# A change to a kernel

A Trainium2 kernel in raw Bass. Each change is traced through the code before it is run; then its result is given, and at the end why.

## The inputs

From the reference program:

~~~python
kernel_name = 'mk_gnn_resnorm_d2_gnn_r32_5546b2'
~~~

The reference program's inputs, by name, type and shape:

~~~text
x: float32 [3125, 128]
src: int32 [53125]
dst: int32 [53125]
edge_type_8: int32 [53125]
L0_gnn_W_w: float32 [8, 128, 128]
L0_gnn_W_al: float32 [8, 128, 128]
L0_gnn_W_ar: float32 [8, 128, 128]
L0_gnn_W_res: float32 [128, 128]
L0_gnn_b_res: float32 [128]
L1_gnn_W1: float32 [128, 128]
L1_gnn_b1: float32 [128]
L1_gnn_g1: float32 [128]
L1_gnn_be1: float32 [128]
L1_gnn_W2: float32 [128, 128]
L1_gnn_b2: float32 [128]
L1_gnn_g2: float32 [128]
L1_gnn_be2: float32 [128]
L1_gnn_W3: float32 [128, 128]
L1_gnn_b3: float32 [128]
~~~

## The kernel

This version passes the check below. Parts that the changes do not touch are left out, as marked.

~~~python
import concourse.bass as bass
from concourse import mybir
from contextlib import ExitStack, contextmanager
import numpy as np
F32 = mybir.dt.float32
F16 = mybir.dt.float16
I32 = mybir.dt.int32
ALU = mybir.AluOpType
ACT = mybir.ActivationFunctionType
AX = mybir.AxisListType
P = 128
N = 3125
F = 128
E = 53125
T = 8
EPS = 1e-5
NB = (N + P - 1) // P
LAST = N - (NB - 1) * P
NPAD = NB * P
KT = (E + P - 1) // P
KG = KT + NB + 1
EB = 4
ER = KT // EB
EW = EB * P
# ... lines 25 to 27 left out
DW = NCH * CH
NOWHERE = 4095
RING = 4
ROUNDS = (NB - 1) // RING
TB = E // N
MARGIN = 5
GW = 16
GB = P // GW
NG = DW // GW
GH = NG // 2
GR = 32
GROWS = 12
GE = GR * GROWS
GT = GE // P
# ... lines 42 to 61 stand in the diff
        k = EB * p + b
        j, i = k // TB, k % TB
        low = i < MARGIN
        base = P * (j - low)
# ... lines 66 to 77 stand in the diff
    def step(self, ins):
        self.n += 1
        ins.then_inc(self.sem, 1)
        self.eng.wait_ge(self.sem, self.at + self.n)
    @contextmanager
    def rounds(self, first, last, per):
        n0 = self.n
        with self.eng.Fori(first, last) as i:
            self.at = (i - first) * per if first else i * per
            yield i
# ... lines 88 to 94 stand in the diff
            return ctx.enter_context(nc.sbuf_tensor(name, shape, dt))
        def sem(name):
            return ctx.enter_context(nc.semaphore(name))
# ... lines 98 to 100 left out
        y_dram = nc.dram_tensor("y_rows", (NPAD, F), F32, kind="Internal").ap()
        x1_dram = nc.dram_tensor("x1_rows", (NPAD, F), F32, kind="Internal").ap()
        packed = nc.dram_tensor("packed_edges", (CROWS, GR), I32, kind="Internal").ap()
        ident = sb("ident", [P, P], F32)
        ident16 = sb("ident16", [P, P], F16)
        ones = sb("ones", [P, P], F32)
        eps = sb("eps", [P, 1], F32)
        iota16 = sb("iota16", [P, KW], F16)
        Wc = sb("Wc", [P, 3, F], F32)
        cols = sb("cols", [P, 7], F32)
        scl = sb("scl", [P, 16], F32)
        row_col = sb("row_col", [P, TB * NB], I32)
        rel_col = sb("rel_col", [P, KT], F32)
        lo_col = sb("lo_col", [P, GT, NG], F16)
        key_col = sb("key_col", [P, GT, NG], F16)
        disC = sb("disC", [P, NB], F32)
        dcc = sb("dcc", [P, NB], F32)
        small = sb("small", [P, 24], F32)
# ... lines 119 to 132 left out
        S = R[:, 0:NPAD]
        disB = R[:, NPAD:2 * NPAD]
        ghl = R[:, 0:TB * 130].bitcast(F16).rearrange("p (t w) -> p t w", w=260)
        at = TB * 130
# ... lines 137 to 143 left out
        def early(n, dt=F32, parts=P):
            a = taken[0]
            taken[0] += n
            assert taken[0] * 2 <= NB * DW
            return Aflat[0:parts, 2 * a:2 * (a + n)].bitcast(dt)
# ... lines 149 to 157 stand in the diff
        e_f = early(4 * EW).rearrange("p (a e) -> p a e", a=4)
        e_tmp = early(EW)
        e_pack = early(EW, I32)
        d_next = early(1)
        n_next = early(2, I32)
        cnt = early(NTHR)
        g_idx = early(2 * GROWS, I32).rearrange("p (h m) -> p h m", h=2)
        g_e = early(2 * GE, I32)
# ... lines 166 to 179 stand in the diff
        onehot_ = early(2 * DW)
        onehot = onehot_.rearrange("p (a d) -> p a d", a=2)
        onehot16 = onehot_.bitcast(F16).rearrange("p (a d) -> p a d", a=4)
# ... lines 183 to 186 left out
        acc = ctx.enter_context(nc.psum_tensor("acc", [P, NCH, 512], F32))
        pst = ctx.enter_context(nc.psum_tensor("pst", [P, 4, P], F32))
        s_const = sem("s_const")
        s_w = sem("s_w")
        s_w1 = sem("s_w1")
        s_e = sem("s_e")
        s_xa = [sem(f"s_xa{h}") for h in range(2)]
        s_ef = sem("s_ef")
        s_et = sem("s_et")
        s_idx = sem("s_idx")
        s_pack = sem("s_pack")
        s_packed = sem("s_packed")
        s_cnt = sem("s_cnt")
        s_off = sem("s_off")
        s_gidx = sem("s_gidx")
        s_gf = sem("s_gf")
        s_gk = sem("s_gk")
        s_gt = sem("s_gt")
        s_gc = sem("s_gc")
        s_viol = sem("s_viol")
        s_vsum = sem("s_vsum")
# ... lines 208 to 221 stand in the diff
        def blk(c):
            return bass.ds(c * P, P)
        def over_blocks(eng, body):
            with eng.Fori(0, ROUNDS) as i:
                for b in range(RING):
                    body(i * RING + b, i, b)
# ... lines 228 to 238 stand in the diff
        g_ga = [sem(f"g_ga{b}") for b in range(2)]
        g_mm = sem("g_mm")
# ... lines 241 to 265 left out
        def agg_pool(pool, q):
            name, k = stages[q]
            rows = table_rows if name == "l0" else y_dram
# ... lines 269 to 276 left out
        def agg_dve(dve, q):
            name, k = stages[q]
            def tiles(i):
                for b in range(2):
                    if name != "deg":
                        if base_g[q] or not isinstance(i, int):
                            dve.wait_ge(g_ga[b], 16 * (base_g[q] // 2) + i * 16)
                        col = row_col if name == "l0" else src_col
# ... lines 285 to 316 left out
        def general_sp(sp):
            for b in range(RING):
                sp.sem_inc(g_st[b], 16)
            def residual(first, l0):
                def body(c, i, b):
                    sp.wait_ge(g_used, first + c + 1)
                    rows = LAST if isinstance(c, int) else P
# ... lines 324 to 329 left out
            def result(stage, dram):
                def body(c, i, b):
                    sp.wait_ge(g_blk, NB * stage + c + 1)
                    rows = LAST if dram is out and isinstance(c, int) else P
                    sp.dma_start(dram[bass.ds(c * P, rows), :], ob[0:rows, b, :]).then_inc(g_st[b], 16)
                return body
            agg_done(sp, 0)
            for first, stage, l0, dram in ((0, 0, True, x1_dram), (NB, 5, False, out)):
                load, put = residual(first, l0), result(stage, dram)
                if stage:
                    for j in range(4):
                        over_blocks(sp, result(j + 1, y_dram))
                    for b in range(RING):
                        sp.wait_ge(g_st[b], 16 * 5 * rounds_of(b) + 16)
                sp.wait_ge(g_used, RING + first)
# ... lines 345 to 347 left out
                over_blocks(sp, both)
            for b in range(RING):
# ... lines 350 to 355 stand in the diff
            nc.gpsimd.iota(iota, pattern=[[1, DW]], base=0, channel_multiplier=0,
                           allow_small_or_imprecise_dtypes=True).then_inc(g_const, 1)
            agg_pool(pool, 1)
            for j in range(4):
                for b in range(RING):
                    pool.wait_ge(g_st[b], 16 * (j + 2) * rounds_of(b) + 16)
                agg_pool(pool, 2 + j)
        def general_act(act):
# ... lines 364 to 367 left out
            def copy_block(stage, func, bias=None, scale=None):
                def body(c, i, b):
                    act.wait_ge(g_tr, NB * stage + c + 1)
                    act.sem_inc(s_pass, 1)
# ... lines 372 to 385 left out
            first = copy_block(1, ACT.Copy)
# ... lines 387 to 419 left out
            first = copy_block(6, ACT.Identity, cols[:, 6:7], 1.0)
# ... lines 421 to 426 left out
        def general_dve(dve):
# ... lines 428 to 433 stand in the diff
            nc.vector.reciprocal(gB, gB).then_inc(g_dis, 1)
            def dis_block(c, i, b):
                dve.wait_ge(g_tr, RING + c + 1)
                nc.vector.tensor_copy(disC[:, bass.ds(c, 1)], pst[:, b % 2, 0:1]).then_inc(g_blk2, 1)
            over_blocks(dve, dis_block)
            agg_dve(dve, 1)
            def norm(c, nv):
                vq.step(nc.vector.bn_stats(bst[:, 0, :], w3t))
                dve.sem_inc(s_pass, 1)
# ... lines 443 to 488 left out
            def fin_block(c, i, b):
                dve.wait_ge(g_tr, RING + NB * 6 + c + 1)
                dve.wait_ge(g_res[b], 32 * rounds_of(b) + 16 * i + 16)
                vq.step(nc.vector.tensor_tensor(w3t, pst[:, b % 2, :], xs[:, b, :], ALU.add))
                dve.sem_inc(g_used, 1)
                norm(c, nvar)
                write_out(c, b, 16 * (5 * rounds_of(b) + i) + 16, NB * 5)
            with vq.rounds(0, ROUNDS, RING * 3) as i:
                for b in range(RING):
# ... lines 498 to 503 stand in the diff
            def dis_block(c, i, b):
                pe.wait_ge(g_hb, c + 1)
                pe.wait_ge(g_blk2, c + 1)
                nc.tensor.transpose(pst[:, b % 2, :], hb[:, b, :], ident[:]).then_inc(g_tr, 1)
# ... lines 508 to 510 left out
            def l0_block(c, i, b):
                pe.wait_ge(g_hb, NB + c + 1)
                nc.tensor.transpose(pst[:, b % 2, :], hb[:, b, :], ident[:]).then_inc(g_tr, 1)
                pe.wait_ge(g_blk, c + 1)
                nc.tensor.transpose(pst[:, 2 + b % 2, :], ob[:, b, :], ident[:]).then_inc(g_tr2, 1)
# ... lines 516 to 525 left out
            def fin_block(c, i, b):
                pe.wait_ge(g_hb, NB * 6 + c + 1)
                pe.wait_ge(g_blk, NB * 5 + c)
                nc.tensor.transpose(pst[:, b % 2, :], hb[:, b, :], ident[:]).then_inc(g_tr, 1)
            over_blocks(pe, fin_block)
        def batch_norm(vq, j):
            vq.step(nc.vector.reciprocal(sd[:, 1:2], sd[:, 0:1]))
# ... lines 533 to 541 stand in the diff
            vq.step(nc.vector.reciprocal(scl[:, at:at + n], scl[:, 8 + at:8 + at + n]))
        k_start = sem("k_start")
        k_ix = sem("k_ix")
# ... lines 545 to 612 left out
        def bank(b):
            return b if isinstance(b, int) else bass.ds(b, 1)
        def quick_pool(pool):
            pool.wait_ge(s_idx, 1)
            def gathers(j, first, last):
                for q in range(len(batches(last))):
# ... lines 619 to 621 left out
                    pool.sem_inc(s_pass, 1)
                    a, e = tiles_of(last, q)
                    for i in range(a, e):
                        pool.indirect_dma_start(out=ghl[:, i, 0:2 * F], out_offset=None, in_=table_rows[:, :],
                                                in_offset=bass.IndirectOffsetOnAxis(ap=islot_q[:, i:i + 1], axis=0)
                                                ).then_inc(k_ld[q], 16)
# ... lines 628 to 635 stand in the diff
                sp.dma_start(xs1[0:rows], x[bass.ds(m * P, rows), :]).then_inc(k_ldm, 16)
                sp.dma_start(rs1, res_dram[blk(m), :]).then_inc(k_ldm, 16)
            def store(m):
                sp.wait_ge(k_ob, m + 1)
                sp.dma_start(x1_dram[blk(m), :], ob1).then_inc(k_x1s, 16)
# ... lines 641 to 651 left out
            for g in range(NGR):
# ... lines 653 to 656 left out
                else:
                    sp.dma_start(out[g * 512:N, :], of[0:LAST, g % 2, 0:F]).then_inc(k_out[g % 2], 16)
# ... lines 659 to 668 stand in the diff
                nc.scalar.activation(w2t, w1t, ACT.Exp).then_inc(k_ex, 1)
            def finish_roots(m):
                act.wait_ge(k_var, m + 1)
                nc.scalar.activation(sd[:, 0:1], mv[:, 0, 1:2], ACT.Sqrt, bias=eps[:], scale=1.0)
                nc.scalar.activation(sd[:, 1:2], small[:, 20:21], ACT.Sqrt).then_inc(k_sq, 1)
            def finish_turn(m):
                act.wait_ge(k_tx, m + 1)
                nc.scalar.copy(hb1, acc[:, 4, 0:F]).then_inc(k_hbx, 1)
            def finish_y(m):
                act.wait_ge(k_y, m + 1)
                act.sem_inc(s_pass, 1)
# ... lines 680 to 709 left out
            for q in range(4):
# ... lines 711 to 713 left out
                def high(g, blocks):
                    act.wait_ge(k_jd, NJ * q + g + 1)
                    act.sem_inc(s_pass, 1)
                    for k, n in enumerate(blocks):
                        v = nc.scalar.activation(Yhl[:, bass.ds(n, 1), 0:F], pst[:, k:k + 1, :], ACT.Copy,
                                                 scale=dcc[:, bass.ds(n, 1)])
                    v.then_inc(k_jh, 1)
# ... lines 721 to 776 left out
        def quick_dve(dve, vq):
# ... lines 778 to 853 left out
            for q in range(4):
# ... lines 855 to 866 left out
                else:
                    if q == 3:
# ... lines 869 to 871 left out
                        vq.step(magnitude(wabs[:], Wc[:, 2, :]))
# ... lines 873 to 879 stand in the diff
                        for k, n in enumerate(blocks):
                            v = stt(Yhl[:, bass.ds(n, 1), F:2 * F].rearrange("p a f -> p (a f)"), pst[:, k, :],
                                    dcc[:, bass.ds(n, 1)], Yhl[:, bass.ds(n, 1), 0:F].rearrange("p a f -> p (a f)"),
                                    ALU.mult, ALU.subtract)
                        v.then_inc(k_jf, 1)
# ... lines 885 to 921 left out
            def rows(g):
# ... lines 923 to 950 left out
        def quick_pe(pe):
# ... lines 952 to 1006 left out
            for q in range(4):
# ... lines 1008 to 1020 left out
                def add(s):
# ... lines 1022 to 1070 left out
                    turn_rows(c - 2)
            for g in range(NCH - 2, NGR):
# ... lines 1073 to 1085 stand in the diff
                at = (1, 0, 2)[j]
                sp.dma_start(e_int[0:ER - 1, at, :], v[0:full].rearrange("(p e) -> p e", e=EW)).then_inc(s_e, 16)
# ... lines 1088 to 1115 stand in the diff
            with sp.Else():
                general_sp(sp)
        @block.gpsimd
        def _(pool):
# ... lines 1120 to 1123 left out
            nc.gpsimd.memset(x_all[:, NB - 1, :], 0.0).then_inc(s_const, 1)
            nc.gpsimd.memset(ident[:], 0.0).then_inc(s_const, 1)
            pool.wait_ge(s_const, 2)
            nc.gpsimd.affine_select(out=ident[:], in_=ident[:], compare_op=ALU.not_equal, fill=1.0, base=0,
                                    pattern=[[-1, P]], channel_multiplier=1).then_inc(s_const, 1)
            nc.gpsimd.memset(ones[:], 1.0)
# ... lines 1130 to 1136 stand in the diff
            nc.gpsimd.memset(src_col[:, KG - 1:KG], 0)
            nc.gpsimd.memset(dst_col[:, KG - 1:KG], float(NOWHERE))
            nc.gpsimd.memset(row_col[:, KT:], 0)
            nc.gpsimd.iota(iota16[:], pattern=[[1, KW]], base=0, channel_multiplier=0,
                           allow_small_or_imprecise_dtypes=True).then_inc(s_const, 1)
            pool.wait_ge(s_gidx, 1)
            pool.wait_ge(s_packed, 32)
            for h in range(2):
                for m in range(GROWS):
                    at = h * GE + m * GR
# ... lines 1147 to 1154 stand in the diff
            with pool.Else():
                general_pool(pool)
        @block.scalar
        def _(act):
            act.dma_start(Ww.rearrange("k (t f) -> k t f", t=T), W_w.rearrange("t k f -> k t f")).then_inc(s_w, 16)
            half = NB // 2
            act.wait_ge(s_const, 1)
            act.dma_start(x_all[:, half:NB - 1, :],
                          x[half * P:(NB - 1) * P, :].rearrange("(c p) f -> p c f", p=P)).then_inc(s_xa[1], 16)
            act.dma_start(x_all[0:LAST, NB - 1, :], x[(NB - 1) * P:N, :]).then_inc(s_xa[1], 16)
# ... lines 1165 to 1201 stand in the diff
            bad = unsorted(act)
            with act.If(bad == 0):
# ... lines 1204 to 1206 left out
        def stt(*a, **k):
            return nc.vector.scalar_tensor_tensor(*a, **k)
        def magnitude(o, i):
            return nc.vector.tensor_scalar(o.bitcast(I32), i.bitcast(I32), 0x7FFFFFFF, None, ALU.bitwise_and)
        @block.vector
        def _(dve):
            vq = Chain(dve, s_vq)
            d, n = e_int[0:ER, 1, :], e_int[0:ER, 0, :]
            ef = e_f[0:ER]
            tmp = e_tmp[0:ER]
            base = cst[0:ER, 8 + NTHR:8 + NTHR + EB]
            top = cst[0:ER, 8 + NTHR + EB:8 + NTHR + 2 * EB]
            def per_tile(v):
                return v.unsqueeze(2).to_broadcast([ER, EB, P])
            def as_tiles(v):
                return v.rearrange("p (b e) -> p b e", b=EB)
            half = NB // 2
# ... lines 1224 to 1282 stand in the diff
            vq.step(nc.vector.tensor_scalar(vall[0:GH, 6:8], small[0:GH, 0:2], float(GE), None, ALU.is_gt))
            vq.step(stt(tmp[:, 0:EW - 1], ef[:, 1, 0:EW - 1], 0.0, ef[:, 1, 1:EW], ALU.add, ALU.is_gt,
                        accum_out=vall[0:ER, 0:1]))
            low(c + 1, 1)
            nc.vector.tensor_tensor(vall[0:ER, 1:2], ef[:, 1, EW - 1:EW], d_next[0:ER], ALU.is_gt)
            nc.vector.tensor_copy(vall[0:ER, 2:3], cnt[0:ER, 0:1])
# ... lines 1289 to 1336 stand in the diff
            with dve.Else():
                general_dve(dve)
# ... lines 1339 to 1357 stand in the diff
                    pe.wait_ge(s_xTs, c)
# ... lines 1359 to 1403 stand in the diff
                                                src_[0:GH, h * GE + e * P:h * GE + (e + 1) * P], ident[0:GH, 0:GH])
# ... lines 1405 to 1414 left out
def kernel(**inputs):
# ... lines 1416 to 1420 left out
    arrays, args = {}, []
    for name in _INS:
        a = _np.ascontiguousarray(inputs[name])
        arrays[f"in_{name}_dram"] = a
        args.append(nc.dram_tensor(f"in_{name}_dram", a.shape, _mybir.dt.from_np(a.dtype), kind="ExternalInput").ap())
# ... lines 1426 to 1431 stand in the diff
    return r.results[0]["out_0_dram"]
~~~

## The check

Each version is built for the chip and then run in the instruction-level simulator with its race detector on. The run must end, and the outputs must be finite and agree with the reference within bounds. A version can fail by a data race, a semaphore race, a deadlock, NaN or inf, wrong values, a read of memory that it has not written, or a refusal by the build. The simulator fills memory that was never written with NaN and refuses most reads of bytes that still belong to an earlier tile.

## Change 1, to the kernel above

~~~diff
--- before.py
+++ after.py
@@ -42,20 +42,25 @@
 KW = NB * GW
 CROWS = (KT * P + GE) // GR
 NTHR = 9
+GCODE = 1 << 16
+KCODE = 1 << 7
+PAD_EDGE = (NOWHERE // GW) * GCODE
+TR = 3
+TROUNDS = (NB - 1) // TR
 BATCH = [(0, 5), (5, 9), (9, 13), (13, 17)]
 OHS = 6
 AHS = 4
 S1 = 17
 S2 = 21
 def constants():
-    c = np.zeros((P, 8 + NTHR + 3 * EB + (NTHR + 1) * (NG + 1)), np.float32)
+    c = np.zeros((P, 8 + NTHR + 2 * EB), np.float32)
     p = np.arange(ER)
     gb = (p * EW * N) // (E * GW) - 3
     c[:ER, 0] = EW
     c[ER - 1, 0] = ETAIL
     c[:LAST, 3] = 1
     for h in range(2):
-        c[:GH, 1 + h] = GW * (GH * h + np.arange(GH))
+        c[:GH, 1 + h] = GCODE * (GH * h + np.arange(GH))
     for m in range(NTHR):
         c[:ER, 8 + m] = GW * (gb + m)
     for b in range(EB):
@@ -66,12 +71,15 @@
         width = np.where(low | (i >= TB - MARGIN), 2 * P, P)
         c[:ER, 8 + NTHR + b] = base
         c[:ER, 8 + NTHR + EB + b] = np.where(j == NB - 1, NOWHERE, base + width - 1)
-    at = 8 + NTHR + 3 * EB
+    return c
+def window_masks():
+    gb = (np.arange(ER) * EW * N) // (E * GW) - 3
     g = np.arange(NG + 1)
-    for m in range(NTHR):
-        c[:ER, at + m * (NG + 1):at + (m + 1) * (NG + 1)] = g[None] == (gb + m)[:, None]
-    c[:ER, at + NTHR * (NG + 1):] = g[None] >= (gb + NTHR)[:, None]
-    return c
+    m = np.zeros((ER, NTHR + 1, NG + 1), np.float16)
+    for k in range(NTHR):
+        m[:, k] = g[None] == (gb + k)[:, None]
+    m[:, NTHR] = g[None] >= (gb + NTHR)[:, None]
+    return m.reshape(ER, -1)
 class Chain:
     def __init__(self, eng, sem):
         self.eng, self.sem, self.n, self.at = eng, sem, 0, 0
@@ -88,7 +96,7 @@
         assert self.n - n0 == per, (self.n - n0, per)
         self.n = n0 + (last - first) * per
         self.at = 0
-def build(nc, x, src, dst, etype, W_w, W_res, b_res, W1, b1, g1, be1, W2, b2, g2, be2, W3, b3, const, out):
+def build(nc, x, src, dst, etype, W_w, W_res, b_res, W1, b1, g1, be1, W2, b2, g2, be2, W3, b3, const, masks, out):
     ctx = ExitStack()
     with ctx:
         def sb(name, shape, dt):
@@ -149,9 +157,11 @@
         Ww = early(T * F)
         Wres = early(F)
         bres = early(F)
-        Wmax = early(F)
-        wtmp = early(F)
-        cst = early(8 + NTHR + 3 * EB + (NTHR + 1) * (NG + 1))
+        bounds = early(1 + F)
+        wtmp = early(3 * F)
+        cst = early(8 + NTHR + 2 * EB)
+        mask16 = early((NTHR + 1) * (NG + 1) // 2)[0:ER].bitcast(F16)
+        cnt16 = early((NTHR + 1) // 2)[0:ER].bitcast(F16)
         x_all = early(NB * F).rearrange("p (c f) -> p c f", f=F)
         g_m = early(GROWS, I32)
         e_int = early(3 * EW, I32).rearrange("p (a e) -> p a e", a=3)
@@ -166,14 +176,16 @@
         g_t = early(2 * GE, I32)
         g_a = early(2 * GE)
         g_b = early(2 * GE)
-        g_c = early(2 * GE)
+        g_w = early(2 * GE, I32)
+        t_src = early(EW, I32)
+        t_dst = early(EW, I32)
         off_i = early(6, I32)
         src_col = early(KG, I32)
         dst_col = early(KG)
         xs = early(RING * F).rearrange("p (a f) -> p a f", f=F)
         hb = early(RING * F).rearrange("p (a f) -> p a f", f=F)
-        trow = early(RING * T * F).bitcast(F16).rearrange("p (a t f) -> p a t f", a=RING, t=T)
-        rrow = early(RING * F).rearrange("p (a f) -> p a f", a=RING)
+        trow = early(TR * T * F).bitcast(F16).rearrange("p (a t f) -> p a t f", a=TR, t=T)
+        rrow = early(TR * F).rearrange("p (a f) -> p a f", a=TR)
         rs = early(RING * F).rearrange("p (a f) -> p a f", f=F)
         ob = early(RING * F).rearrange("p (a f) -> p a f", f=F)
         iota = early(DW)
@@ -208,14 +220,14 @@
         s_flag = sem("s_flag")
         s_bnd = sem("s_bnd")
         s_bnp = sem("s_bnp")
-        s_xin = [sem(f"s_xin{b}") for b in range(RING)]
+        s_xin = [sem(f"s_xin{b}") for b in range(TR)]
         s_scl = sem("s_scl")
         s_xt = sem("s_xt")
         s_xTs = sem("s_xTs")
         s_mm1 = sem("s_mm1")
         s_thi = sem("s_thi")
         s_tlo = sem("s_tlo")
-        s_tw = [sem(f"s_tw{b}") for b in range(RING)]
+        s_tw = [sem(f"s_tw{b}") for b in range(TR)]
         s_vq = sem("s_vq")
         s_pass = sem("s_pass")
         block = ctx.enter_context(nc.Block())
@@ -228,11 +240,15 @@
             body(NB - 1, ROUNDS, 0)
         def rounds_of(b):
             return ROUNDS + (b == 0)
+        def table_stored(b):
+            return 32 * (TROUNDS + (b == 0)) + 32
         def chunk(c):
             return bass.ds(c * CH, CH)
         def unsorted(eng):
             eng.wait_ge(s_flag, 1)
             return eng.value_load(flag[0:1, 0:1], min_val=0, max_val=1)
+        g_et = sem("g_et")
+        g_col = sem("g_col")
         g_const = sem("g_const")
         g_isl = sem("g_isl")
         g_oh = sem("g_oh")
@@ -350,6 +366,7 @@
                 sp.wait_ge(g_st[b], 16 * 6 * rounds_of(b) + 16)
         def general_pool(pool):
             pool.wait_ge(s_idx, 1)
+            pool.wait_ge(g_col, 1)
             nc.gpsimd.memset(zero, 0.0)
             nc.gpsimd.memset(gB, 1.0)
             nc.gpsimd.memset(gS, 0.0)
@@ -428,6 +445,11 @@
             vq = Chain(dve, g_vq)
             dve.sem_inc(g_used, RING)
             dve.sem_inc(g_blk2, 1)
+            dve.wait_ge(g_et, 1)
+            for j, col in enumerate((src_col, dst_col)):
+                v = nc.vector.tensor_copy(col[:, 0:KT].rearrange("q (p b) -> q b p", b=EB),
+                                          acc[:, j, 0:KT].rearrange("q (b p) -> q b p", b=EB))
+            v.then_inc(g_col, 1)
             dve.wait_ge(g_const, 1)
             agg_dve(dve, 0)
             dve.wait_ge(g_drain, NCH)
@@ -498,6 +520,12 @@
                     fin_block(i * RING + b, i, b)
             fin_block(NB - 1, ROUNDS, 0)
         def general_pe(pe):
+            for j in range(2):
+                for b in range(EB):
+                    m = nc.tensor.transpose(acc[:, j, b * ER:(b + 1) * ER], e_f[0:ER, j, b * P:(b + 1) * P],
+                                            ident[0:ER, 0:ER])
+            m.then_inc(g_et, 1)
+            pe.wait_ge(g_col, 1)
             pe.wait_ge(g_const, 1)
             agg_pe(pe, 0)
             pe.sem_inc(g_tr, RING)
@@ -533,9 +561,11 @@
             vq.step(nc.vector.tensor_tensor(gs[:, 0:1], sd[:, 1:2], cols[:, 3 * j + 1:3 * j + 2], ALU.mult))
             vq.step(nc.vector.tensor_tensor(sd[:, 1:2], mv[:, 0, 0:1], gs[:, 0:1], ALU.mult))
             return nc.vector.tensor_tensor(gs[:, 1:2], cols[:, 3 * j + 2:3 * j + 3], sd[:, 1:2], ALU.subtract)
-        def nc_scale(vq, rows, at, n):
+        def power_scale(vq, rows, at, n, times=None):
             b = small[:, 12:12 + n]
             vq.step(nc.vector.reduce_max(b, rows, axis=AX.X))
+            if times is not None:
+                vq.step(nc.vector.tensor_scalar(b, b, times, None, ALU.mult))
             vq.step(nc.vector.tensor_scalar(b, b, 1e-30, None, ALU.max))
             vq.step(nc.vector.tensor_scalar(b.bitcast(I32), b.bitcast(I32), 0x7F800000, None, ALU.bitwise_and))
             vq.step(nc.vector.tensor_scalar(scl[:, 8 + at:8 + at + n], b, 2.0 ** -14, None, ALU.mult))
@@ -628,8 +658,8 @@
             over_rounds(pool, gathers)
         def quick_sp(sp):
             sp.sem_inc(k_x1s, 16)
-            for b in range(RING):
-                sp.wait_ge(s_tw[b], 32 * rounds_of(b) + 32)
+            for b in range(TR):
+                sp.wait_ge(s_tw[b], table_stored(b))
             def load(m):
                 sp.wait_ge(k_used, m + 1)
                 rows = LAST if isinstance(m, int) and m == NB - 1 else P
@@ -659,10 +689,11 @@
             for b in range(2):
                 sp.wait_ge(k_out[b], 16 * ((NGR + 1 - b) // 2))
         def quick_act(act):
+            act.wait_ge(s_idx, 1)
             for a, e in BATCH:
                 nc.scalar.copy(islot_q[:, a:e], row_col[:, a:e]).then_inc(k_ix, 1)
-            for b in range(RING):
-                act.wait_ge(s_tw[b], 32 * rounds_of(b) + 32)
+            for b in range(TR):
+                act.wait_ge(s_tw[b], table_stored(b))
             act.wait_ge(k_start, 1)
             def finish_exp(m):
                 act.wait_ge(k_z, m + 1)
@@ -873,7 +904,7 @@
                         nc.vector.tensor_scalar(wabs[:], wabs[:], small[:, 16:17], 1.01, ALU.mult,
                                                 ALU.mult).then_inc(k_mx, 1)
                         dve.wait_ge(k_mx, 2)
-                        nc_scale(vq, pst[:, 3:4, :], 4, 1)
+                        power_scale(vq, pst[:, 3:4, :], 4, 1)
                     nc.vector.tensor_scalar(dcc[:], disC[:], scl[:, q + 1:q + 2], None, ALU.mult).then_inc(k_dcc, 1)
                     def low(g, blocks):
                         dve.wait_ge(k_jh, NJ * (q - 1) + g + 1)
@@ -1073,13 +1104,16 @@
                 turn_rows(g)
         @block.sync
         def _(sp):
-            for b in range(RING):
+            for b in range(TR):
                 sp.sem_inc(s_tw[b], 32)
             half = NB // 2
             def load_x(c, count, b):
                 rows = LAST if isinstance(c, int) and c == NB - 1 else P
                 sp.dma_start(xs[0:rows, b, :], x[bass.ds(c * P, rows), :]).then_inc(s_xin[b], 16)
+            load_x(0, 0, 0)
             sp.dma_start(x_all[:, 0:half, :], x[0:half * P, :].rearrange("(c p) f -> p c f", p=P)).then_inc(s_xa[0], 16)
+            for b in range(1, TR):
+                load_x(b, 0, b)
             sp.wait_ge(s_const, 1)
             full = (ER - 1) * EW
             for j, v in enumerate((dst, src, etype)):
@@ -1088,28 +1122,30 @@
                 sp.dma_start(e_int[ER - 1:ER, at, 0:ETAIL], v[full:E].rearrange("(a e) -> a e", a=1)).then_inc(s_e, 16)
             sp.dma_start(n_next[0:ER - 2, :], dst[EW:full].rearrange("(p e) -> p e", e=EW)[:, 0:2]).then_inc(s_e, 16)
             sp.dma_start(n_next[ER - 2:ER - 1, :], dst[full:full + 2].rearrange("(p e) -> p e", e=2)).then_inc(s_e, 16)
-            for b in range(RING):
-                load_x(b, 0, b)
-            sp.wait_ge(s_pack, 1)
-            rows = KT * P // GR
-            sp.dma_start(packed[0:rows, :].rearrange("(p r) e -> p (r e)", r=EW // GR), e_pack[0:ER, :]).then_inc(s_packed, 16)
-            sp.dma_start(packed[rows:CROWS, :], g_t[0:CROWS - rows, 0:GR]).then_inc(s_packed, 16)
             def store(c, i, b):
                 sp.wait_ge(s_thi, c + 1)
                 sp.dma_start(res_dram[blk(c), :], rrow[:, b, :]).then_inc(s_tw[b], 16)
                 sp.wait_ge(s_tlo, c + 1)
                 sp.dma_start(table[blk(c), :], trow[:, b, :, :].rearrange("p t f -> p (t f)")).then_inc(s_tw[b], 16)
-            with sp.Fori(0, ROUNDS - 1) as i:
-                for b in range(RING):
-                    sp.wait_ge(s_xTs, i * RING + b + 1)
-                    load_x((i + 1) * RING + b, i + 1, b)
-                    store(i * RING + b, i, b)
-            for b in range(RING):
+            def in_and_out(first, last):
+                with sp.Fori(first, last) as i:
+                    for b in range(TR):
+                        sp.wait_ge(s_xTs, i * TR + b + 1)
+                        load_x((i + 1) * TR + b, i + 1, b)
+                        store(i * TR + b, i, b)
+            in_and_out(0, 2)
+            sp.wait_ge(s_const, 4)
+            sp.wait_ge(s_pack, 1)
+            rows = KT * P // GR
+            sp.dma_start(packed[0:rows, :].rearrange("(p r) e -> p (r e)", r=EW // GR), e_pack[0:ER, :]).then_inc(s_packed, 16)
+            sp.dma_start(packed[rows:CROWS, :], g_t[0:CROWS - rows, 0:GR]).then_inc(s_packed, 16)
+            in_and_out(2, TROUNDS - 1)
+            for b in range(TR):
                 if b == 0:
-                    sp.wait_ge(s_xTs, NB - RING)
-                    load_x(NB - 1, ROUNDS, 0)
-                store((ROUNDS - 1) * RING + b, ROUNDS - 1, b)
-            store(NB - 1, ROUNDS, 0)
+                    sp.wait_ge(s_xTs, NB - TR)
+                    load_x(NB - 1, TROUNDS, 0)
+                store((TROUNDS - 1) * TR + b, TROUNDS - 1, b)
+            store(NB - 1, TROUNDS, 0)
             bad = unsorted(sp)
             with sp.If(bad == 0):
                 quick_sp(sp)
@@ -1130,7 +1166,7 @@
             nc.gpsimd.memset(eps[:], EPS)
             nc.gpsimd.memset(vall[:], 0.0)
             nc.gpsimd.iota(g_m, pattern=[[1, GROWS]], base=0, channel_multiplier=0)
-            nc.gpsimd.memset(g_t[:], NOWHERE * 4096)
+            nc.gpsimd.memset(g_t[:], PAD_EDGE)
             nc.gpsimd.iota(src_col[:, KT:KT + NB], pattern=[[P, NB]], base=0, channel_multiplier=1)
             nc.gpsimd.iota(dst_col[:, KT:KT + NB], pattern=[[P, NB]], base=0, channel_multiplier=1,
                            allow_small_or_imprecise_dtypes=True)
@@ -1147,8 +1183,8 @@
                     pool.indirect_dma_start(out=g_e[0:GH, at:at + GR], out_offset=None, in_=packed[:, :],
                                             in_offset=bass.IndirectOffsetOnAxis(ap=g_idx[0:GH, h, m:m + 1], axis=0)
                                             ).then_inc(s_gf, 16)
-            for b in range(RING):
-                pool.wait_ge(s_tw[b], 32 * rounds_of(b) + 32)
+            for b in range(TR):
+                pool.wait_ge(s_tw[b], table_stored(b))
             bad = unsorted(pool)
             with pool.If(bad == 0):
                 quick_pool(pool)
@@ -1165,37 +1201,43 @@
             act.dma_start(Wres, W_res).then_inc(s_w, 16)
             act.dma_start(bres[0:1, :], b_res.rearrange("(a f) -> a f", a=1)).then_inc(s_w, 16)
             act.dma_start(cst, const).then_inc(s_w, 16)
+            act.dma_start(mask16, masks).then_inc(s_w, 16)
             for j, w in enumerate((W1, W2, W3)):
                 act.dma_start(Wc[:, j, :], w).then_inc(s_w1, 16)
             for j, v in enumerate((b1, g1, be1, b2, g2, be2, b3)):
                 act.dma_start(cols[:, j:j + 1], v.rearrange("(f a) -> f a", a=1)).then_inc(s_w1, 16)
-            act.wait_ge(s_et, 1)
-            for j, col in enumerate((src_col, dst_col, row_col, rel_col)):
-                v = nc.scalar.copy(col[:, 0:KT].rearrange("q (p b) -> q b p", b=EB),
-                                   acc[:, j, 0:KT].rearrange("q (b p) -> q b p", b=EB))
-            v.then_inc(s_idx, 1)
             def turned(c, b):
                 act.wait_ge(s_xt, c + 1)
                 nc.scalar.copy(hb[:, b, :], pst[:, b, :]).then_inc(s_xTs, 1)
             def high(c, i, b):
                 act.wait_ge(s_mm1, c + 1)
                 act.wait_ge(s_tw[b], 32 * i + 32)
-                k = 3 * (b % 2)
-                nc.scalar.copy(rrow[:, b, :], acc[:, k + 2, 0:F])
+                nc.scalar.copy(rrow[:, b, :], acc[:, 6, 0:F])
                 nc.scalar.activation(trow[:, b, :, 0:F],
-                                     acc[:, k:k + 2, :].rearrange("p a (u f) -> p (a u) f", f=F), ACT.Copy,
+                                     acc[:, 2 * b:2 * b + 2, :].rearrange("p a (u f) -> p (a u) f", f=F), ACT.Copy,
                                      scale=scl[:, 0:1]).then_inc(s_thi, 1)
             turned(0, 0)
+            turned(1, 1)
             act.wait_ge(s_scl, 1)
-            with act.Fori(0, ROUNDS) as i:
-                for b in range(RING):
-                    c = i * RING + b
-                    turned(c + 1, (b + 1) % RING)
+            high(0, 0, 0)
+            turned(2, 2)
+            high(1, 0, 1)
+            turned(3, 0)
+            high(2, 0, 2)
+            with act.Fori(1, TROUNDS) as i:
+                for b in range(TR):
+                    c = i * TR + b
+                    turned(c + 1, (b + 1) % TR)
                     high(c, i, b)
-            high(NB - 1, ROUNDS, 0)
+            high(NB - 1, TROUNDS, 0)
+            act.wait_ge(s_et, 1)
+            for j, col in enumerate((row_col, rel_col)):
+                v = nc.scalar.copy(col[:, 0:KT].rearrange("q (p b) -> q b p", b=EB),
+                                   acc[:, 2 + j, 0:KT].rearrange("q (b p) -> q b p", b=EB))
+            v.then_inc(s_idx, 1)
             act.wait_ge(s_gt, 1)
             for h in range(2):
-                for col, bank in ((key_col, h), (lo_col, 2 + h)):
+                for col, bank in ((key_col, 4 + h), (lo_col, h)):
                     v = nc.scalar.copy(col[:, :, h * GH:(h + 1) * GH],
                                        acc[:, bank, 0:GT * GH].rearrange("p (e g) -> p e g", e=GT))
             v.then_inc(s_gc, 1)
@@ -1224,59 +1266,68 @@
             dve.wait_ge(s_xa[0], 16)
             nc.vector.tensor_reduce(small[:, 3:4], x_all[:, 0:half, :].rearrange("p c f -> p (c f)"), AX.X, ALU.max,
                                     apply_absolute_value=True)
-            dve.wait_ge(s_const, 4)
-            dve.wait_ge(s_e, 16 * 8)
-            stt(e_pack[0:ER], d, 4096.0, n, ALU.mult, ALU.add).then_inc(s_pack, 1)
-            nc.vector.tensor_copy(ef[:, 0, :], n)
-            vq.step(nc.vector.tensor_copy(ef[:, 1, :], d))
-            dve.wait_ge(s_w, 16 * 4)
-            stt(ef[:, 2, :], n, float(T), e_int[0:ER, 2, :], ALU.mult, ALU.add)
-            nc.vector.tensor_tensor(as_tiles(ef[:, 3, :]), as_tiles(ef[:, 1, :]), per_tile(base),
-                                    ALU.subtract).then_inc(s_ef, 1)
             dve.wait_ge(s_xa[1], 32)
             vq.step(nc.vector.tensor_reduce(small[:, 4:5], x_all[:, half:NB, :].rearrange("p c f -> p (c f)"), AX.X,
                                             ALU.max, apply_absolute_value=True))
-            nc.vector.tensor_tensor(small[:, 3:4], small[:, 3:4], small[:, 4:5], ALU.max).then_inc(s_bnd, 1)
-            nc.vector.tensor_reduce(Wmax, Ww.rearrange("k (t f) -> k f t", t=T), AX.X, ALU.max,
-                                    apply_absolute_value=True)
+            nc.vector.tensor_tensor(bounds[:, 0:1], small[:, 3:4], small[:, 4:5], ALU.max)
+            dve.wait_ge(s_w, 16 * 5)
+            nc.vector.tensor_reduce(bounds[:, 1:1 + F], Ww.rearrange("k (t f) -> k f t", t=T), AX.X, ALU.max,
+                                    apply_absolute_value=True).then_inc(s_bnd, 1)
+            dve.wait_ge(s_const, 4)
+            dve.wait_ge(s_e, 16 * 8)
+            nc.vector.tensor_copy(ef[:, 0, :], n)
+            vq.step(nc.vector.tensor_copy(ef[:, 1, :], d))
+            dve.wait_ge(s_bnp, 1)
+            vq.step(nc.vector.tensor_copy(small[:, 5:6], acc[:, 5, 0:1]))
+            power_scale(vq, acc[:, 5:6, 1:1 + F], 0, 1, small[:, 5:6])
+            dve.sem_inc(s_scl, 1)
             def threshold(m):
                 return nc.vector.tensor_scalar(tmp, ef[:, 1, :], cst[0:ER, 8 + m:9 + m], None, ALU.is_lt, ALU.add,
                                                accum_out=cnt[0:ER, m:m + 1])
-            vq.step(threshold(0))
-            dve.wait_ge(s_bnp, 1)
-            vq.step(nc.vector.reduce_max(small[0:1, 4:5], acc[0:1, 6, 8:8 + P], axis=AX.X))
-            dve.sem_inc(s_bnd, 1)
-            vq.step(threshold(1))
-            dve.wait_ge(s_bnp, 2)
-            vq.step(nc.vector.tensor_copy(small[:, 5:6], acc[:, 6, 4:5]))
-            nc.vector.tensor_scalar(wtmp, Wmax, small[:, 5:6], None, ALU.mult).then_inc(s_bnd, 1)
-            vq.step(threshold(2))
-            dve.wait_ge(s_bnp, 3)
-            nc_scale(vq, acc[:, 6:7, 0:F], 0, 1)
-            dve.sem_inc(s_scl, 1)
             def low(c, b):
                 dve.wait_ge(s_thi, c + 1)
-                k = 3 * (b % 2)
-                stt(trow[:, b, :, F:2 * F], acc[:, k:k + 2, :].rearrange("p a (u f) -> p (a u) f", f=F),
+                stt(trow[:, b, :, F:2 * F], acc[:, 2 * b:2 * b + 2, :].rearrange("p a (u f) -> p (a u) f", f=F),
                     scl[:, 0:1], trow[:, b, :, 0:F], ALU.mult, ALU.subtract).then_inc(s_tlo, 1)
-            for m in range(3, NTHR - 1):
-                vq.step(threshold(m))
-            threshold(NTHR - 1).then_inc(s_cnt, 1)
-            for b in range(RING):
-                low(b, b)
+            vq.step(threshold(0))
+            low(0, 0)
+            vq.step(threshold(1))
+            vq.step(threshold(2))
+            low(1, 1)
+            vq.step(threshold(3))
+            vq.step(threshold(4))
+            low(2, 2)
+            vq.step(threshold(5))
+            vq.step(threshold(6))
+            low(3, 0)
+            vq.step(threshold(7))
+            vq.step(threshold(8))
+            nc.vector.tensor_copy(cnt16[:, 0:NTHR], cnt[0:ER])
+            nc.vector.tensor_copy(cnt16[:, NTHR:NTHR + 1], cst[0:ER, 0:1]).then_inc(s_cnt, 1)
+            low(4, 1)
+            nc.vector.tensor_scalar(t_src[0:ER], n, 7, None, ALU.logical_shift_right)
+            vq.step(nc.vector.tensor_scalar(t_dst[0:ER], d, 4, None, ALU.logical_shift_right))
+            low(5, 2)
+            vq.step(stt(e_pack[0:ER], t_src[0:ER], float(GW * KCODE - P), n, ALU.mult, ALU.add))
+            vq.step(stt(e_pack[0:ER], d, float(KCODE), e_pack[0:ER], ALU.mult, ALU.add))
+            low(6, 0)
+            stt(e_pack[0:ER], t_dst[0:ER], float(GCODE - GW * KCODE), e_pack[0:ER], ALU.mult,
+                ALU.add).then_inc(s_pack, 1)
+            low(7, 1)
             dve.wait_ge(s_off, 1)
-            dve.wait_ge(s_cnt, 1)
-            vq.step(nc.vector.tensor_copy(off_i[0:GH, 0:4], acc[0:GH, 6, 0:4]))
+            vq.step(nc.vector.tensor_copy(off_i[0:GH, 0:4], acc[0:GH, 5, 0:4]))
             vq.step(nc.vector.tensor_scalar(off_i[0:GH, 0:2], off_i[0:GH, 0:2], 5, None, ALU.logical_shift_right))
             for h in range(2):
                 v = nc.vector.tensor_tensor(g_idx[0:GH, h, :], g_m[0:GH, :],
                                             off_i[0:GH, h:h + 1].to_broadcast([GH, GROWS]), ALU.add)
             v.then_inc(s_gidx, 1)
+            low(8, 2)
+            nc.vector.tensor_tensor(as_tiles(ef[:, 3, :]), as_tiles(ef[:, 1, :]), per_tile(base), ALU.subtract)
+            stt(ef[:, 2, :], n, float(T), e_int[0:ER, 2, :], ALU.mult, ALU.add).then_inc(s_ef, 1)
             stt(small[0:GH, 0:2], off_i[0:GH, 0:2], -float(GR), off_i[0:GH, 2:4], ALU.mult, ALU.add)
-            with dve.Fori(1, ROUNDS - 2) as i:
-                for b in range(RING):
-                    low(i * RING + b, b)
-            c = (ROUNDS - 2) * RING
+            with dve.Fori(3, TROUNDS - 2) as i:
+                for b in range(TR):
+                    low(i * TR + b, b)
+            c = (TROUNDS - 2) * TR
             low(c, 0)
             nc.vector.tensor_copy(valid[:], cst[:, 3:4])
             vq.step(nc.vector.tensor_copy(d_next[0:ER], n_next[0:ER, 0:1]))
@@ -1289,48 +1340,41 @@
             nc.vector.tensor_tensor(vall[0:ER, 3:4], cst[0:ER, 0:1], cnt[0:ER, NTHR - 1:NTHR], ALU.subtract)
             vq.step(stt(as_tiles(tmp), as_tiles(ef[:, 1, :]), 0.0, per_tile(base), ALU.add, ALU.is_lt,
                         accum_out=vall[0:ER, 4:5]))
+            low(c + 2, 2)
             vq.step(stt(as_tiles(tmp), as_tiles(ef[:, 1, :]), 0.0, per_tile(top), ALU.add, ALU.is_gt,
                         accum_out=vall[0:ER, 5:6]))
-            low(c + 2, 2)
             nc.vector.reduce_sum(small[:, 2:3], vall[:], axis=AX.X).then_inc(s_viol, 1)
+            c += TR
+            low(c, 0)
             dve.wait_ge(s_w1, 16 * 10)
-            magnitude(e_f[:, 0, F:4 * F], Wc[:, :, :].rearrange("p j f -> p (j f)"))
+            magnitude(wtmp[:], Wc[:, :, :].rearrange("p j f -> p (j f)"))
             for j in range(2):
                 magnitude(small[:, 6 + j:7 + j], cols[:, 3 * j + 1:3 * j + 2])
                 v = magnitude(small[:, 8 + j:9 + j], cols[:, 3 * j + 2:3 * j + 3])
             vq.step(v)
             vq.step(stt(small[:, 10:12], small[:, 6:8], 1.01 * N ** 0.5, small[:, 8:10], ALU.mult, ALU.add))
-            nc.vector.tensor_scalar(e_f[:, 0, F:2 * F], e_f[:, 0, F:2 * F], 1.01 * F ** 0.5, None, ALU.mult)
+            nc.vector.tensor_scalar(wtmp[:, 0:F], wtmp[:, 0:F], 1.01 * F ** 0.5, None, ALU.mult)
             for j in range(2):
-                w = e_f[:, 0, (2 + j) * F:(3 + j) * F]
+                w = wtmp[:, (1 + j) * F:(2 + j) * F]
                 v = nc.vector.tensor_scalar(w, w, small[:, 10 + j:11 + j], None, ALU.mult)
             v.then_inc(s_bnd, 1)
-            low(c + 3, 3)
-            e, t, a, b, cc = g_e[0:GH], g_t[0:GH], g_a[0:GH], g_b[0:GH], g_c[0:GH]
-            c += RING
-            low(c, 0)
+            low(c + 1, 1)
+            e, t, w = g_e[0:GH], g_t[0:GH], g_w[0:GH]
             dve.wait_ge(s_gf, 16 * 2 * GROWS)
-            vq.step(nc.vector.tensor_scalar(t, e, 12, None, ALU.logical_shift_right))
+            nc.vector.tensor_scalar(t, e, P - 1, None, ALU.bitwise_and)
             for h in range(2):
-                v = nc.vector.tensor_scalar(a[:, h * GE:(h + 1) * GE], t[:, h * GE:(h + 1) * GE],
-                                            cst[0:GH, 1 + h:2 + h], None, ALU.subtract)
+                half_ = slice(h * GE, (h + 1) * GE)
+                v = nc.vector.tensor_scalar(w[:, half_], e[:, half_], cst[0:GH, 1 + h:2 + h], None, ALU.subtract)
             vq.step(v)
-            low(c + 1, 1)
-            vq.step(nc.vector.tensor_scalar(b, a, float(GW), None, ALU.is_ge))
-            nc.vector.tensor_scalar(cc, a, 0.0, float(GW - 1), ALU.max, ALU.min)
-            vq.step(nc.vector.tensor_scalar(t, e, 4095, 7, ALU.bitwise_and, ALU.logical_shift_right))
             low(c + 2, 2)
-            vq.step(stt(b, a, 0.0, b, ALU.is_lt, ALU.add))
-            vq.step(stt(cc, b, 1024.0, cc, ALU.mult, ALU.add))
-            low(c + 3, 3)
-            vq.step(stt(a, t, float(GW), cc, ALU.mult, ALU.add))
-            vq.step(nc.vector.tensor_scalar(t, e, P - 1, None, ALU.bitwise_and))
-            nc.vector.tensor_copy(b, t).then_inc(s_gk, 1)
+            vq.step(nc.vector.tensor_scalar(w, w, 7, None, ALU.arith_shift_right))
+            nc.vector.tensor_copy(g_a[0:GH], w)
+            nc.vector.tensor_copy(g_b[0:GH], t).then_inc(s_gk, 1)
             low(NB - 1, 0)
             dve.wait_ge(s_vsum, 1)
             nc.vector.tensor_scalar(flag[:], acc[:, 6, 4:5], 1.0, None, ALU.min).then_inc(s_flag, 1)
-            dve.wait_ge(s_bnp, 4)
-            nc_scale(vq, pst[:, 0:3, :], 1, 3)
+            dve.wait_ge(s_bnp, 2)
+            power_scale(vq, pst[:, 0:3, :], 1, 3)
             bad = unsorted(dve)
             with dve.If(bad == 0):
                 quick_dve(dve, vq)
@@ -1339,19 +1383,6 @@
         @block.tensor
         def _(pe):
             pe.wait_ge(s_const, 4)
-            pe.wait_ge(s_ef, 1)
-            for j in range(4):
-                for b in range(EB):
-                    m = nc.tensor.transpose(acc[:, j, b * ER:(b + 1) * ER], e_f[0:ER, j, b * P:(b + 1) * P],
-                                            ident[0:ER, 0:ER])
-            m.then_inc(s_et, 1)
-            pe.wait_ge(s_bnd, 1)
-            nc.tensor.transpose(acc[0:1, 6, 8:8 + P], small[:, 3:4], ident[:]).then_inc(s_bnp, 1)
-            pe.wait_ge(s_bnd, 2)
-            nc.tensor.matmul(acc[:, 6, 4:5], ones[0:1, :], small[0:1, 4:5], start=True, stop=True).then_inc(s_bnp, 1)
-            pe.wait_ge(s_bnd, 3)
-            nc.tensor.matmul(acc[:, 6, 0:F], ones[:], wtmp, start=True, stop=True).then_inc(s_bnp, 1)
-            pe.wait_ge(s_w, 16 * 4)
             def turn(c, count, b):
                 pe.wait_ge(s_xin[b], 16 * count + 16)
                 if not isinstance(c, int) or c:
@@ -1359,45 +1390,67 @@
                 nc.tensor.transpose(pst[:, b, :], xs[:, b, :], ident[:]).then_inc(s_xt, 1)
             def products(c, b):
                 pe.wait_ge(s_xTs, c + 1)
-                if not isinstance(c, int) or c >= 2:
-                    pe.wait_ge(s_tlo, c - 1)
-                k = 3 * (b % 2)
+                if not isinstance(c, int) or c >= 3:
+                    pe.wait_ge(s_tlo, c - 2)
                 for h in range(2):
-                    nc.tensor.matmul(acc[:, k + h, 0:512], hb[:, b, :], Ww[:, h * 512:(h + 1) * 512], start=True,
+                    nc.tensor.matmul(acc[:, 2 * b + h, 0:512], hb[:, b, :], Ww[:, h * 512:(h + 1) * 512], start=True,
                                      stop=True)
-                nc.tensor.matmul(acc[:, k + 2, 0:F], hb[:, b, :], Wres, start=True, stop=False)
-                nc.tensor.matmul(acc[:, k + 2, 0:F], ones[0:1, :], bres[0:1, :], start=False,
-                                 stop=True).then_inc(s_mm1, 1)
-            def table_round(i):
-                for b in range(RING):
-                    turn(i * RING + b + 1, i + (b + 1) // RING, (b + 1) % RING)
-                    products(i * RING + b, b)
-            pe.wait_ge(s_idx, 1)
+                if not isinstance(c, int) or c >= 1:
+                    pe.wait_ge(s_thi, c)
+                nc.tensor.matmul(acc[:, 6, 0:F], hb[:, b, :], Wres, start=True, stop=False)
+                nc.tensor.matmul(acc[:, 6, 0:F], ones[0:1, :], bres[0:1, :], start=False, stop=True).then_inc(s_mm1, 1)
+            def turn_next(i, b):
+                turn(i * TR + b + 1, i + (b + 1) // TR, (b + 1) % TR)
+            pe.wait_ge(s_w, 16 * 5)
             turn(0, 0, 0)
-            table_round(0)
+            turn_next(0, 0)
+            products(0, 0)
+            pe.wait_ge(s_bnd, 1)
+            nc.tensor.matmul(acc[:, 5, 0:1 + F], ones[:], bounds[:], start=True, stop=True).then_inc(s_bnp, 1)
+            turn_next(0, 1)
+            products(1, 1)
+            pe.wait_ge(s_scl, 1)
+            turn_next(0, 2)
+            products(2, 2)
+            for b in range(TR):
+                turn_next(1, b)
+                products(TR + b, b)
+            for b in range(2):
+                turn_next(2, b)
+                products(2 * TR + b, b)
+            pe.wait_ge(s_tlo, 2 * TR)
             pe.wait_ge(s_cnt, 1)
-            pe.wait_ge(s_scl, 1)
-            at = 8 + NTHR + 3 * EB
             for j in range(4):
                 h, nxt = j % 2, j // 2
                 for m in range(NTHR + 1):
-                    a = at + m * (NG + 1) + h * GH + nxt
-                    rhs = cnt[0:ER, m:m + 1] if m < NTHR else cst[0:ER, 0:1]
-                    v = nc.tensor.matmul(acc[0:GH, 6, j:j + 1], cst[0:ER, a:a + GH], rhs, start=(m == 0),
+                    a = m * (NG + 1) + h * GH + nxt
+                    v = nc.tensor.matmul(acc[0:GH, 5, j:j + 1], mask16[:, a:a + GH], cnt16[:, m:m + 1], start=(m == 0),
                                          stop=(m == NTHR))
             v.then_inc(s_off, 1)
-            with pe.Fori(1, ROUNDS) as i:
-                table_round(i)
+            turn_next(2, 2)
+            pe.wait_ge(s_gidx, 1)
+            products(3 * TR - 1, 2)
+            with pe.Fori(3, TROUNDS) as i:
+                for b in range(TR):
+                    turn_next(i, b)
+                    products(i * TR + b, b)
             products(NB - 1, 0)
-            pe.wait_ge(s_xTs, NB)
-            pe.wait_ge(s_bnd, 4)
-            nc.tensor.matmul(pst[:, 0:3, :].rearrange("p q f -> p (q f)"), ones[:], e_f[:, 0, F:4 * F], start=True,
+            pe.wait_ge(s_ef, 1)
+            pe.wait_ge(s_tlo, NB - 2)
+            for j in range(2):
+                for b in range(EB):
+                    v = nc.tensor.transpose(acc[:, 2 + j, b * ER:(b + 1) * ER], e_f[0:ER, 2 + j, b * P:(b + 1) * P],
+                                            ident[0:ER, 0:ER])
+            v.then_inc(s_et, 1)
+            pe.wait_ge(s_viol, 1)
+            pe.wait_ge(s_thi, NB)
+            nc.tensor.matmul(acc[:, 6, 4:5], ones[:], small[:, 2:3], start=True, stop=True).then_inc(s_vsum, 1)
+            pe.wait_ge(s_bnd, 2)
+            nc.tensor.matmul(pst[:, 0:3, :].rearrange("p q f -> p (q f)"), ones[:], wtmp[:], start=True,
                              stop=True).then_inc(s_bnp, 1)
-            pe.wait_ge(s_viol, 1)
-            nc.tensor.matmul(acc[:, 6, 4:5], ones[:], small[:, 2:3], start=True, stop=True).then_inc(s_vsum, 1)
             pe.wait_ge(s_gk, 1)
             pe.wait_ge(s_tlo, NB)
-            for src_, bank in ((g_a, 0), (g_b, 2)):
+            for src_, bank in ((g_a, 4), (g_b, 0)):
                 for h in range(2):
                     for e in range(GT):
                         v = nc.tensor.transpose(acc[:, bank + h, e * GH:(e + 1) * GH],
@@ -1426,6 +1479,9 @@
     c = constants()
     arrays["const_dram"] = c
     args.append(nc.dram_tensor("const_dram", c.shape, _mybir.dt.float32, kind="ExternalInput").ap())
+    m = window_masks()
+    arrays["masks_dram"] = m
+    args.append(nc.dram_tensor("masks_dram", m.shape, _mybir.dt.float16, kind="ExternalInput").ap())
     args.append(nc.dram_tensor("out_0_dram", (N, F), _mybir.dt.float32, kind="ExternalOutput").ap())
     build(nc, *args)
     r = _run(nc, [arrays], core_ids=[0])
~~~

### Trace

1. Hunks in order.
- Constants: `GCODE`, `KCODE`, `PAD_EDGE`, `TR = 3`, `TROUNDS = 24 // 3 = 8`; `cst` shrinks; masks move to an fp16 input `masks`.
- `early`: new `bounds`, `mask16`, `cnt16`, `g_w`, `t_src`, `t_dst`; `wtmp` grows to 3F; `trow`, `rrow` get 3 slots.
- `s_xin`, `s_tw` get 3 members; `table_stored(b)`; new `g_et`, `g_col`.
- General path: PE transposes `e_f` 0,1 into acc banks 0,1; DVE copies them to `src_col`, `dst_col`.
- `power_scale` gains `times`; `quick_act` waits on `s_idx`.
- SP: earlier x loads, ring of 3, `packed` stores after two rounds.
- ACT: `high` reads banks 2b, 2b+1 and 6; column copies move to the end; `key_col` from banks 4,5, `lo_col` from 0,1.
- DVE: new bounds, packing and decode; `low` interleaved.
- PE: products in banks 2b, 2b+1 and 6; bank 5 shared with the bounds and offset matmuls.

2. Numbers. NB = 25, KT = 416, ER = 104, EW = 512. `table_stored`: block 24 uses slot 0, so slot 0 has 9 stores of 32 plus the initial 32 = 320, others 8 × 32 + 32 = 288. The formula gives both. `s_w` has five DMAs (Ww, Wres, bres, cst, mask16) = 80 = `16 * 5`. `s_bnd` and `s_bnp` each get two increments, waited at 1 and 2.

3. Loop cover. SP: rounds 0..1 and 2..6 load blocks 3..23 and store 0..20; the tail loads 24 after `s_xTs >= 22` (slot 0 held block 21, turned) and stores 21..24. ACT: `high` 0,1,2, then 3..23, then 24; `turned` 0..24. DVE `low`: 0..8, loop 9..17, 18,19,20, then 21,22,23, 24. PE: products 0..7, 8, 9..23, 24. `turn` waits `16 * count + 16`: turn 3 has count 1, slot 0, value 32, the second load. All complete.

4. Does the start deadlock? PE: turn 0, turn 1 (needs `s_xTs >= 1`, ACT `turned(0)`), products 0, bounds matmul, turn 2. ACT: `turned(1)`, then `s_scl`, which DVE raises after `s_bnp >= 1`. `products(1)` needs `s_thi >= 1`, from `high(0)` after `s_scl`. No cycle. SP waits on `s_pack` after store 5; DVE raises it after `low(6)`, needing block 6, loaded in round 1. `s_off` follows products 7, needing block 7 and turn 8, also loaded in round 1. `s_gidx` precedes `low(8)`. `s_gf` needs `s_packed`, issued long before. The late waits on `s_et`, `s_viol`, `s_gk` come after DVE work that needs only `s_thi`. The chain ends.

5. Bank 5. The bounds matmul writes it; DVE reads; `pe.wait_ge(s_scl, 1)` precedes `products(2, 2)`, and `power_scale` ends in `vq.step`. The offset matmuls wait `s_tlo >= 6`, so `low(5)` has read banks 4,5. `products(8, 2)` waits `s_gidx`, raised after the stepped copy into `off_i`. The Trainium skill, page "PSUM — Partial Sum Buffer", says a first matmul clears bits and not data, so finished columns j survive the next group. Closed.

6. Banks 0 to 6 in the ring. `products(c)` waits `s_tlo >= c - 2`, so `low(c-3)` is done. Bank 6 waits `s_thi >= c`; that increment sits on the activation after the `rrow` copy, a pattern shared with the old `high`, on a FIFO queue. Late transposes into banks 2,3 wait `s_tlo >= 23` (block 22, slot 1). Banks 4,5,0,1 wait `s_tlo >= 25`. ACT reads 2,3 while PE writes other banks. The `s_vsum` matmul waits `s_thi >= 25`.

7. `hb` and `pst` slots. `turned(c)` overwrites `hb[b]`, last read by `products(c-3)`; turn c follows products c-2 on PE and `s_xt` rides on it. `turn(c)` waits `s_xTs >= c`. `trow[b]` reuse: `high` waits `s_tw[b] >= 32i + 32`, the full count of the previous round's two stores. Ordered.

8. Neighbours on DVE. The Trainium skill, page "VectorE: DVE Perf Modes", says a same-engine read after write needs a semaphore or an intervening op. `bounds[:, 0:1]` reads `small[3:5]` after a step. `cnt16` copies follow `vq.step(threshold(8))`. `t_src` is covered by the step on `t_dst`. `e_pack` is stepped twice; the third write follows. `g_idx`, `w`, `t`: the step on `v` covers `t` and `w`; `g_a` reads `w` after a step. `wtmp` scaling follows steps. DVE's write of `g_t` follows `s_gf`, behind `s_packed >= 32`. `valid` and `tmp` keep their order.

9. Packing arithmetic. Code = (d>>4)·65536 + (d&15)·128 + (n>>7)·2048 + (n&127). First: `t_src·1920 + n` gives the n fields. Second adds d·128, at most about 449,000 for real edges. Third adds `t_dst·63488`; for real edges the total is at most 195·65536 + 51,199, near 12.8M, below 2^24 = 16.8M. The same DVE page gives exactness below 2^24. `PAD_EDGE` = 255·65536 = 16,711,680, also below. Decode: `(e - g·65536) >> 7` is (n>>7)·16 + (d&15) within the group, under KW = 400; other groups give 512 or more, or negatives. In fp16 large keys round but stay at or above 512, at most 32,640, finite. This matches the old key.

10. fp16 offsets. Counts are at most 512 and masks 0 or 1, exact in fp16; both operands are fp16. `mask16`: whether NG + 1 times 10 halves fits is even by the factor 10. `cnt16` has 10 columns, all written.

11. Scale. The old bound was max|x| · Σ_k Wmax; the new one uses the sum over partitions of row maxima, up to 128 times larger. High parts shrink from about 2^14 to 2^7 at the bound. The hi/lo pair is floating, so only fp16 subnormals of `lo` lose bits, about 2^-24 absolute against values of order 1 to 30. Precision stays ample. How `scl[8]` undoes the scale is left out.

12. Removed waits. PE no longer waits `s_idx`; ACT's column copies now precede `quick_act`, with the added `act.wait_ge(s_idx, 1)`. `rel_col` readers in `quick_dve` are left out; `k_ix` follows `s_idx`. The early `load_x(0, 0, 0)` precedes `s_const`, but `xs` has no printed earlier writer. Block 24 loads LAST rows into a slot already filled. `general_pe` writes banks 0,1 after `unsorted`, with ACT's `lo_col` read of those banks pending on `s_gc`; the lines before it are left out, and that branch runs only for unsorted edges.

13. Legality and space. `bitcast(F16)` on a partition slice, `arith_shift_right` on int32, and a subtract int32 to int32 with an fp32 pointer scalar are ordinary forms. `early` grows by about 1024 + 256 words and drops 1152 ring words plus half of the masks' words. The bound cannot be formed, and the net change is negative.

14. Weighing. No printed line shows a fault. The riskiest new access is the triple use of bank 5, closed by `pe.wait_ge(s_scl, 1)`, `pe.wait_ge(s_tlo, 2 * TR)` and `pe.wait_ge(s_gidx, 1)`. The remaining risk is a race with omitted quick-path readers. The forecast is a pass.

Verdict before the run: it passes the check (chance of passing: 62 in 100).

### Result

The version passed the check.

## Why change 1 passed

A near version failed with a data race:

~~~text
RaceCondition: Single-core race (core 0)
READ(row_col) without proper synchronization with prior op WRITE(row_col) which is Activation instruction #93, but this READ is only synchronized with Activation instructions through #92.
Prior Instruction I-1276 : ACT TensorCopy wait:S[s_et]>=1 out=[dt.int32@row_col_set:[[425, 128], [1, 4], [4, 104]]] in=[dt.float32@acc_set+1024:[[3584, 128], [1, 416]]] 
Current Instruction I-1295 : ACT TensorCopy out=[dt.int32@islot_q_set:[[17, 128], [1, 5]]] in=[dt.int32@row_col_set:[[425, 128], [1, 5]]]  update:S[k_ix]++1
~~~

From that version to this one:

~~~diff
--- before.py
+++ after.py
@@ -690,4 +690,5 @@
                 sp.wait_ge(k_out[b], 16 * ((NGR + 1 - b) // 2))
         def quick_act(act):
+            act.wait_ge(s_idx, 1)
             for a, e in BATCH:
                 nc.scalar.copy(islot_q[:, a:e], row_col[:, a:e]).then_inc(k_ix, 1)
~~~

The weakest place is `row_col`. The change moves its ScalarE fill behind the table loop of the ACT block and drops `pe.wait_ge(s_idx, 1)`. In the earlier kernel that wait came before `turn(0, 0, 0)`, and ACT then waited on `s_xt`, so the write was ordered before `quick_act` through PE. The added `act.wait_ge(s_idx, 1)` restores the order: `s_idx` rises on the `rel_col` copy, issued right after the `row_col` copy.

The near version lacks that line. I-1276 is the `row_col` copy (`acc_set+1024`, bank 2, waiting on `s_et`). I-1295 is `nc.scalar.copy(islot_q[:, a:e], row_col[:, a:e])` for batch (0, 5). The read is synchronised only through #92, likely the last `high` activation, reached through `s_thi`, `s_vsum` and `s_flag`.

The message shows the missing order: a read after a write on the same engine, here ScalarE, needs a semaphore wait or an explicit drain, and the five copies in between do not count. The Trainium skill, "VectorE: DVE Perf Modes", says the compiler also demands a semaphore there. Its finding that one intervening op removes the hazard was measured on DVE only. Whether the near version reads stale `row_col` on a chip is not run.

The trace in hindsight. The forecast was right. Step 12 decided it by pairing the removed PE wait with `act.wait_ge(s_idx, 1)`, without naming the same-engine read; step 14 ranked bank 5 riskier.

Step 9, "at most 32,640, finite", is false: `PAD_EDGE` shifted by 7 is 130,560 for group 0, beyond fp16. Keys likely stay small because groups gather nearby rows; the run gave finite outputs.

Step 4, "needs only `s_thi`", is false: `s_gk` also follows waits on `s_w1` and `s_gf`.

Step 12, "runs only for unsorted edges", is false: `flag` comes from the sum of all of `vall`, which also counts groups above `GE` and edges outside `base` and `top`.

Steps 11 to 13 rested on left-out lines. The pass settles space, precision and the quick-path readers for this run, but not the general path.

To carry over. When a write moves later in an engine's stream or another engine's wait on it is removed, list every reader, those on the same engine included. Find a semaphore wait that follows the write's completion for each, since the old order may have come through another engine.
